# A change to a kernel

A Trainium2 kernel in raw Bass. Each change is traced through the code before it is run; then its result is given, and at the end why.

## The inputs

The reference program's inputs, by name, type and shape:

~~~text
L0_attn_x: float32 [16, 256, 128]
L0_attn_Wq: float32 [128, 1024]
L0_attn_bq: float32 [1024]
L0_attn_Wk: float32 [128, 1024]
L0_attn_bk: float32 [1024]
L0_attn_Wv: float32 [128, 1024]
L0_attn_bv: float32 [1024]
L0_attn_Wo: float32 [1024, 128]
L0_ffn_router_w: float32 [8, 128]
L0_ffn_router_b: float32 [8]
L0_ffn_gate_w: float32 [8, 512, 128]
L0_ffn_up_w: float32 [8, 512, 128]
L0_ffn_down_w: float32 [8, 128, 512]
L1_attn_w_dk: float32 [128, 128]
L1_attn_b_dk: float32 [128]
L1_attn_w_dv: float32 [128, 128]
L1_attn_b_dv: float32 [128]
L1_attn_w_uk: float32 [128, 128]
L1_attn_b_uk: float32 [128]
L1_attn_w_uv: float32 [128, 128]
L1_attn_b_uv: float32 [128]
L1_attn_w_o: float32 [128, 128]
L1_attn_b_o: float32 [128]
L1_ffn_router_w: float32 [128, 8]
L1_ffn_router_b: float32 [8]
L1_ffn_w1: float32 [8, 128, 256]
L1_ffn_b1: float32 [8, 256]
L1_ffn_w2: float32 [8, 256, 128]
L1_ffn_b2: float32 [8, 128]
L1_ffn_sw1: float32 [2, 128, 256]
L1_ffn_sb1: float32 [2, 256]
L1_ffn_sw2: float32 [2, 256, 128]
L1_ffn_sb2: float32 [2, 128]
~~~

## The kernel

This version passes the check below. Parts that the changes do not touch are left out, as marked.

~~~python
from contextlib import ExitStack
import concourse.bass as bass
from concourse import mybir
F32 = mybir.dt.float32
F32R = mybir.dt.float32r
BF16 = mybir.dt.bfloat16
U32 = mybir.dt.uint32
ALU = mybir.AluOpType
ACT = mybir.ActivationFunctionType
AX = mybir.AxisListType
P = 128
B, T = 16, 256
NT = B * T
QB = T // P
GT = 512
# ... lines 16 to 25 left out
H1, DH1 = 16, 8
E1, F1, S1 = 8, 256, 2
# ... lines 28 to 30 left out
HOT_ROWS = LOW + E0
MASKED = -(2.0 ** 120)
class Counter:
    def __init__(self, eng, sem):
        self.eng, self.sem, self.base, self.per, self.k, self.i = eng, sem, 0, 0, 0, None
    def loop(self, i, per):
        assert self.i is None
# ... lines 38 to 41 left out
    def value(self):
        v = self.base + self.k
        return v if self.i is None else self.i * self.per + v
    def done(self, ins):
        self.k += 1
        ins.then_inc(self.sem, 1)
        self.eng.wait_ge(self.sem, self.value())
    def done_apart(self, ins, spare):
        self.done(ins)
# ... lines 51 to 57 left out
def attention0(nc, ctx, g, d):
    sb = lambda name, shape, dt=F32: ctx.enter_context(nc.sbuf_tensor("a0_" + name, shape, dt))
    sem = lambda name: ctx.enter_context(nc.semaphore("a0_" + name))
    SCALE = DK0 ** -0.5
    SW = 3 * P
# ... lines 63 to 77 left out
    prob = sb("prob", [P, 2, 2, SW])
# ... lines 79 to 98 left out
    loaded_c, loaded_w, x_in = sem("loaded_c"), sem("loaded_w"), sem("x_in")
    consts, w_split = sem("consts"), sem("w_split")
    xtr_ps, xt_act, xt_done = sem("xtr_ps"), sem("xt_act"), sem("xt_done")
    qk_ps, qk_done, v_ps, v_done = sem("qk_ps"), sem("qk_done"), sem("v_ps"), sem("v_done")
    sc_ps, nmx_done, exp_done, prob_done = sem("sc_ps"), sem("nmx_done"), sem("exp_done"), sem("prob_done")
    pt_ps, pt_done, pv_ps, ot_done = sem("pt_ps"), sem("pt_done"), sem("pv_ps"), sem("ot_done")
    y_ps, res_done, xres_done = sem("y_ps"), sem("res_done"), sem("xres_done")
    var_done, rstd_done, nrm_done = sem("var_done"), sem("rstd_done"), sem("nrm_done")
    ntr_ps, nt_act, nt_done = sem("ntr_ps"), sem("nt_act"), sem("nt_done")
    init, dve_chain, pool_chain = sem("init"), sem("dve_chain"), sem("pool_chain")
    stage_in = [sem("stage_in0"), sem("stage_in1")]
    stage_free = sem("stage_free")
    x_d = d["x"].rearrange("b (q p) f -> b p q f", p=P)
    with nc.Block() as block:
        @block.sync
        def _(sp):
            sp.dma_start(xin[:], x_d[0]).then_inc(x_in, 16)
            sp.dma_start(w32[:, 0, :], d["wq"]).then_inc(loaded_w, 16)
            sp.dma_start(w32[:, 1, :], d["wk"]).then_inc(loaded_w, 16)
            sp.dma_start(bias[:], d["bqkv"]).then_inc(loaded_c, 16)
            sp.dma_start(wo[:], d["wo"].rearrange("(h p) n -> p h n", p=P)).then_inc(loaded_c, 16)
            def loads(j, last=False):
                for half in range(2):
                    i = j * 2 + half
                    sp.wait_ge(stage_free, i + 1)
                    sp.dma_start(stage[:, half, :], d["w0"][:, bass.ds(i * (W0C // 2), W0C // 2)]
                                 ).then_inc(stage_in[half], 16)
                    sp.wait_ge(xres_done, i + 2)
                    sp.wait_ge(xtr_ps, i + 1)
                    nxt = 0 if last and half else i + 1
                    sp.dma_start(xin[:], x_d[bass.ds(nxt, 1)].rearrange("a p q f -> p (a q) f")).then_inc(x_in, 16)
            with sp.Fori(0, B // 2 - 1) as j:
# ... lines 131 to 133 left out
        def _(act):
            act.dma_start(g.ident[:], d["ident"]).then_inc(loaded_c, 16)
# ... lines 136 to 138 left out
            nc.scalar.activation(wqk_h[:], w32, ACT.Copy).then_inc(w_split, 1)
            def activations():
                nc.scalar.activation(xt[:], QK[:, 0:T], ACT.Copy).then_inc(xt_act, 1)
                nc.scalar.activation(xt_h[:], QK[:, 0:T], ACT.Copy).then_inc(xt_act, 1)
            def exps(slot, h):
                for q in range(QB):
                    at = slice(0, P) if q == 0 else slice(P, SW)
                    last = nc.scalar.activation(prob[:, slot, h, at], S[:, 2 * slot + h, at], ACT.Exp,
# ... lines 147 to 155 left out
            with act.Fori(0, B) as i:
                for hp in range(HP):
# ... lines 158 to 161 left out
                    nc.scalar.activation(probt[:, hp % 2], PT[:, :, 0:SW], ACT.Copy).then_inc(pt_done, 1)
                    if hp == 2:
                        act.wait_ge(ntr_ps, i + 1)
                        nc.scalar.activation(g.xth[:, bass.ds(i * T + (PAD - T), T)], QK[:, 0:T],
                                             ACT.Copy).then_inc(nt_act, 1)
# ... lines 167 to 176 left out
            nc.scalar.activation(g.xth[:, PAD + NT - T:PAD + NT], QK[:, 0:T], ACT.Copy).then_inc(nt_act, 1)
        @block.gpsimd
        def _(pool):
# ... lines 180 to 186 left out
            with pool.Fori(0, B // 2) as j:
                for half in range(2):
# ... lines 189 to 191 left out
                    nc.gpsimd.tensor_tensor(xres[:], xin[:], one[:].unsqueeze(2).to_broadcast([P, QB, P]), ALU.mult
# ... lines 193 to 197 left out
                    nc.gpsimd.tensor_tensor(g.wh[:, at], stage[:, half, :], one[:].to_broadcast(stage[:, half, :].shape), ALU.mult).then_inc(pool_chain, 1)
                    pool.wait_ge(pool_chain, i + 1)
                    nc.gpsimd.tensor_tensor(g.wl[:, at], stage[:, half, :], g.wh[:, at].bitcast(F32),
                                            ALU.subtract).then_inc(stage_free, 1)
# ... lines 202 to 204 left out
        def _(dve):
            chain = Counter(dve, dve_chain)
            dve.wait_ge(loaded_c, 5 * 16)
            nc.vector.tensor_copy(mask[:], mask32[:]).then_inc(consts, 1)
            nc.vector.tensor_copy(identb[:], g.ident[:]).then_inc(consts, 1)
            dve.wait_ge(w_split, 1)
            nc.vector.tensor_tensor(wqk_l[:], w32, wqk_h[:].bitcast(F32), ALU.subtract).then_inc(w_split, 1)
            def activations(n):
                dve.wait_ge(xt_act, n)
                nc.vector.tensor_tensor(xt_l[:], xt[:], xt_h[:].bitcast(F32), ALU.subtract).then_inc(xt_done, 1)
            def evac_qk(hp, n):
                dve.wait_ge(qk_ps, n)
                for j in range(2):
                    last = nc.vector.tensor_scalar(qkt[:, hp % 2, j, :], QK[:, j * T:(j + 1) * T],
                                                   bias[:, j, hp % HP:hp % HP + 1], None, ALU.add)
# ... lines 220 to 224 left out
            def maxima(slot, n):
                dve.wait_ge(sc_ps, n)
                nc.vector.reduce_max(mx[:, slot, 0, :], S[:, 2 * slot:2 * slot + 2, 0:P], AX.X)
                chain.done(nc.vector.reduce_max(mx[:, slot, 1, :], S[:, 2 * slot:2 * slot + 2, P:SW], AX.X))
                nc.vector.tensor_scalar(nmx[:, slot], mx[:, slot], -SCALE, None, ALU.mult).then_inc(nmx_done, 1)
            def normalise(slot, h, n):
                dve.wait_ge(exp_done, n)
                chain.done(nc.vector.reciprocal(rl[:, slot, h, :], lsum[:, slot, h, :]))
                nc.vector.tensor_scalar(prob[:, slot, h, 0:P], prob[:, slot, h, 0:P], rl[:, slot, h, 0:1], None, ALU.mult)
                nc.vector.tensor_scalar(prob[:, slot, h, P:SW], prob[:, slot, h, P:SW], rl[:, slot, h, 1:2], None,
                                        ALU.mult).then_inc(prob_done, 1)
            def residual(n):
                dve.wait_ge(y_ps, n)
                dve.wait_ge(xres_done, n)
                chain.done(nc.vector.tensor_tensor(res[:], QK[:, 0:QB * P].rearrange("p (q n) -> p q n", q=QB), xres[:],
                                                   ALU.add))
# ... lines 241 to 246 left out
                chain.done(last)
                nc.vector.tensor_scalar(veps[:], mv[:, :, 1], EPS, None, ALU.add).then_inc(var_done, 1)
            def layernorm():
                for q in range(QB):
                    last = nc.vector.tensor_scalar(nrm[:, q, :], res[:, q, :], mv[:, q, 0:1], rstd[:, q:q + 1],
                                                   ALU.subtract, ALU.mult)
# ... lines 253 to 264 left out
            with dve.Fori(0, B) as i:
                chain.loop(i, HP * 3 + 3)
                for hp in range(HP):
# ... lines 268 to 270 left out
                    if hp == 2:
                        dve.wait_ge(nt_act, i + 1)
                        at = bass.ds(i * T + (PAD - T), T)
                        nc.vector.tensor_tensor(g.xtl[:, at], QK[:, 0:T], g.xth[:, at].bitcast(F32),
                                                ALU.subtract).then_inc(nt_done, 1)
# ... lines 276 to 290 left out
            nc.vector.tensor_tensor(g.xtl[:, PAD + NT - T:PAD + NT], QK[:, 0:T], g.xth[:, PAD + NT - T:PAD + NT].bitcast(F32),
                                    ALU.subtract).then_inc(nt_done, 1)
        @block.tensor
        def _(pe):
            def rows_to_columns(src, signal):
                for q in range(QB):
                    last = nc.tensor.transpose(QK[:, q * P:(q + 1) * P], src[:, q, :], g.ident[:])
# ... lines 298 to 334 left out
            pe.wait_ge(consts, 2)
# ... lines 336 to 341 left out
            with pe.Fori(0, B) as i:
                for hp in range(HP):
                    s = i * HP + hp
                    pe.wait_ge(prob_done, s * 2 + 2)
                    for h in range(2):
                        for t in range(3):
                            last = nc.tensor.transpose(PT[:, h, t * P:(t + 1) * P],
                                                       prob[:, hp % 2, h, t * P:(t + 1) * P], g.ident[:])
# ... lines 350 to 385 left out
def moe(nc, ctx, g, d, tag, gated):
    sb = lambda name, shape, dt=F32: ctx.enter_context(nc.sbuf_tensor(tag + name, shape, dt))
    sem = lambda name: ctx.enter_context(nc.semaphore(tag + name))
    FB = FB0 if gated else FB1
    U = (E0 if gated else E1 + S1) * FB
    WC = W0C if gated else W1C
    UP0 = F0 if gated else 0
    DN0 = 2 * F0 if gated else F1
    E = E0
    spread_at = [8 + (3 if gated else 1) * e for e in range(E)]
    D = 2 if gated else 4
    LAG = D // 2
    ROUTED = E * FB
    on_act = lambda w: gated or w % 4 != 3
    ON_ACT = sum(map(on_act, range(U)))
    leaves = lambda w: max(w - D + 1, 1) if w >= LAG else w - D + 1
    rw32 = sb("rw32", [P, P])
    rw_h, rw_l = sb("rw_h", [P, P], F32R), sb("rw_l", [P, P], F32R)
    ident_r = sb("ident_r", [P, P], F32R)
    rb = sb("rb", [P, 1])
    iota = sb("iota", [P, E])
    ROWS = HOT_ROWS
    hot32 = sb("hot32", [ROWS, E, P])
    hot = sb("hot", [ROWS, E, P], F32R)
    logit = sb("logit", [P, GT])
    lt = sb("lt", [P, GB, E])
# ... lines 412 to 417 left out
    comb2 = sb("comb2", [P, 2, GB, E])
    comb = sb("comb", [P, GB, P])
    cb = sb("cb", [ROWS, GT], F32R)
    wb = sb("wb", [P, E, GT])
# ... lines 422 to 424 left out
    if gated:
        x32, xw32 = sb("x32", [P, GT]), sb("xw32", [P, GT])
        xw_h, xw_l = sb("xw_h", [P, 2, GT], F32R), sb("xw_l", [P, 2, GT], F32R)
        one = sb("one", [P, 1])
    rt = sb("rt", [P, GT])
    stats, mv = sb("stats", [P, GB, 6]), sb("mv", [P, GB, 2])
    veps, rstd, halfs = sb("veps", [P, GB]), sb("rstd", [P, GB]), sb("halfs", [P, GB])
    nrm = sb("nrm", [P, GB, P])
    if not gated:
        b1 = sb("b1", [P, U])
        b2_32 = sb("b2_32", [ROWS, P])
        b2_h, b2_l = sb("b2_h", [ROWS, P], F32R), sb("b2_l", [ROWS, P], F32R)
        sb2 = sb("sb2", [P, S1])
# ... lines 438 to 444 stand in the diff
        "y_ps", "rt_done", "rows_ps", "var_done", "rstd_done", "nrm_done", "ntr_ps", "nt_act", "rows_free"))
    logit_ps, logit_done, lt_ps, gap_done, th_done, comb_done, ct_ps, cb_done, wb_ps, wb_done = (sem(n) for n in (
        "logit_ps", "logit_done", "lt_ps", "gap_done", "th_done", "comb_done", "ct_ps", "cb_done", "wb_ps", "wb_done"))
    stored = sem("stored")
    LOADS = 5 if gated else 8
    with nc.Block() as block:
        @block.sync
        def _(sp):
            names = [(rw32, "rw"), (rb, "rb"), (iota, "iota"), (hot32, "hot")] + (
                [] if gated else [(b1, "b1"), (b2_32, "b2"), (sb2, "sb2")])
            for tile, name in names:
                sp.dma_start(tile[:], d[tag + name] if name not in ("iota", "hot") else d[name]).then_inc(loaded, 16)
            sp.dma_start(rt[:], d["zeros"]).then_inc(loaded, 16)
            if not gated:
                sp.sem_inc(stored, 16)
                with sp.Fori(0, NG) as n:
                    sp.wait_ge(nrm_done, n + 1)
                    sp.dma_start(d["out"][bass.ds(n * GT, GT)].rearrange("(b p) f -> p b f", p=P), nrm[:]
                                 ).then_inc(stored, 16)
                sp.wait_ge(nrm_done, NG + 1)
                sp.dma_start(d["out"][NG * GT:(NG + 1) * GT].rearrange("(b p) f -> p b f", p=P), nrm[:]
                             ).then_inc(stored, 16)
                sp.wait_ge(stored, 16 * (NG + 2))
        @block.tensor
        def _(pe):
            def project(w, at, n, xw_n):
                e, f = w // FB, w % FB
                c = slice(e * WC + f * P, e * WC + (f + 1) * P)
                if n is not None:
                    pe.wait_ge(prod_done if gated else act_done, n)
                last = split_mm(nc, G[:, w % D, :], g.wh[:, c], g.wl[:, c], g.xth[:, at], g.xtl[:, at], True, True)
                if gated:
# ... lines 477 to 487 left out
            def router_logits(at, n):
                pe.wait_ge(cb_done, n)
                split_mm(nc, R, rw_h[:], rw_l[:], g.xth[:, at], g.xtl[:, at], True, True).then_inc(logit_ps, 1)
            def router_rows(n):
                pe.wait_ge(logit_done, n)
                for b in range(GB):
                    last = nc.tensor.transpose(R[:, b * P:(b + 1) * P], logit[:, b * P:(b + 1) * P], g.ident[:])
                last.then_inc(lt_ps, 1)
            def router_columns(n):
                pe.wait_ge(comb_done, n)
                for b in range(GB):
                    last = nc.tensor.transpose(R[:, b * P:(b + 1) * P], comb[:, b, :], g.ident[:])
# ... lines 500 to 508 stand in the diff
                for b in range(GB):
                    last = nc.tensor.transpose(N[:, b * P:(b + 1) * P], rt[:, b * P:(b + 1) * P], g.ident[:])
                last.then_inc(rows_ps, 1)
            def columns(n):
                pe.wait_ge(nrm_done, n)
                for b in range(GB):
                    last = nc.tensor.transpose(N[:, b * P:(b + 1) * P], nrm[:, b, :], g.ident[:])
                last.then_inc(ntr_ps, 1)
            pe.wait_ge(loaded, LOADS * 16)
            first = slice(PAD, PAD + GT)
            pe.wait_ge(consts, 2)
# ... lines 520 to 529 stand in the diff
                    w = u + D
                    project(w % U, here if w < U else ahead, n * U + u + 1, n * E + w // FB + 1)
                    if u == 0:
                        router_logits(ahead, n + 1)
                    if u == 1:
                        rows(n + 1)
                    if u == 2:
                        router_rows(n + 2)
                    if u == 5 and gated:
                        columns(n + 1)
                    if u == 6:
# ... lines 541 to 545 left out
                    if u == 0:
                        nc.tensor.matmul(Y, ident_r[:], g.xth[:, here], start=False, stop=False)
                        nc.tensor.matmul(Y, ident_r[:], g.xtl[:, here], start=False, stop=False)
                        if not gated:
                            nc.tensor.matmul(Y, b2_h[:], cb[:], start=False, stop=False)
                            nc.tensor.matmul(Y, b2_l[0:E], cb[0:E], start=False, stop=False)
                    for e in range(E):
# ... lines 553 to 555 left out
            if gated:
                columns(NG + 1)
        @block.scalar
        def _(act):
            def activate(w, k):
                act.wait_ge(up_ps, k * U + w + 1)
                looped = not isinstance(k, int)
                if gated:
# ... lines 564 to 566 left out
                elif w < ROUTED:
# ... lines 568 to 574 left out
            def high(w, k):
                if w < ROUTED:
                    act.wait_ge(prod_done, k * ROUTED + w + 1)
                else:
                    act.wait_ge(act_done, k * U + w + 1)
                if not isinstance(k, int):
                    act.wait_ge(down_ps, k * U + leaves(w))
                nc.scalar.activation(hid_h[:, w % D, :], hid[:, w % D, :], ACT.Copy).then_inc(hi_done, 1)
            def tanh(n):
                act.wait_ge(gap_done, n)
                nc.scalar.activation(th[:], gap[:], ACT.Tanh, scale=0.5).then_inc(th_done, 1)
            def spread(e, n, used):
# ... lines 587 to 593 stand in the diff
                    last = nc.scalar.activation(rt[:], Y, ACT.Copy)
                else:
                    last = nc.scalar.activation(rt[:], Y, ACT.Identity, bias=sb2m[:, 1:2])
                last.then_inc(rt_done, 1)
            def columns(at, n):
                act.wait_ge(ntr_ps, n)
                nc.scalar.activation(g.xth[:, at], N, ACT.Copy).then_inc(nt_act, 1)
            act.wait_ge(loaded, LOADS * 16)
            act.wait_ge(consts, 2)
            act.sem_inc(rt_done, 1)
            tanh(1)
            for e in range(E):
# ... lines 606 to 610 left out
            with act.Fori(0, NG) as n:
                for u in range(U):
                    for e in range(E):
                        if spread_at[e] + 1 == u:
                            spread(e, n + 2, n * E + e + 1 if gated else n * ROUTED + (e + 1) * FB)
                    if u == 4:
                        tanh(n + 2)
                    if u == 6 and gated:
# ... lines 619 to 625 left out
            if gated:
                columns(slice(NG * GT, (NG + 1) * GT), NG + 1)
        @block.gpsimd
        def _(pool):
            chain = Counter(pool, pool_chain)
            def gather_input(at):
                chain.done(nc.gpsimd.tensor_tensor(x32[:], g.xth[:, at].bitcast(F32), g.xtl[:, at].bitcast(F32), ALU.add))
            def weigh_input(e, k, free):
                pool.wait_ge(wb_done, k * E + e + 1)
                chain.done(nc.gpsimd.tensor_tensor(xw32[:], x32[:], wb[:, e, :], ALU.mult))
                if free is not None:
                    pool.wait_ge(up_ps, free)
                chain.done(nc.gpsimd.tensor_tensor(xw_h[:, e % 2, :], xw32[:], one[:].to_broadcast([P, GT]), ALU.mult))
                nc.gpsimd.tensor_tensor(xw_l[:, e % 2, :], xw32[:], xw_h[:, e % 2, :].bitcast(F32), ALU.subtract
                                        ).then_inc(xw_done, 1)
                pool.wait_ge(xw_done, k * E + e + 1)
            def weigh(w, k):
                pool.wait_ge(act_done, k * U + w + 1)
                if not isinstance(k, int):
                    pool.wait_ge(hid_done, k * U + w - D + 1)
                if w % FB == 0:
                    pool.wait_ge(wb_done, k * E + w // FB + 1)
                nc.gpsimd.tensor_tensor(hid[:, w % D, :], act_out[:, w % 2, :], wb[:, w // FB, :], ALU.mult
# ... lines 649 to 652 left out
            if gated:
                nc.gpsimd.memset(one[:], 1.0)
            nc.gpsimd.memset(halfs[:], -0.5).then_inc(consts, 1)
            if gated:
                pool.wait_ge(consts, 2)
# ... lines 658 to 662 left out
            with pool.Fori(0, NG) as n:
                if gated:
                    chain.loop(n, 2 * E + 1)
                    for e in range(1, E):
# ... lines 667 to 670 left out
                    weigh_input(0, n + 1, n * U + (E - 1) * FB)
# ... lines 672 to 678 left out
            if gated:
# ... lines 680 to 682 left out
        def _(dve):
            chain = Counter(dve, dve_chain)
            def product(w, k):
                dve.wait_ge(act_done, k * U + w + 1)
                if not isinstance(k, int):
                    dve.wait_ge(hid_done, k * U + w - 1)
                nc.vector.tensor_tensor(hid[:, w % D, :], act_out[:, w % 2, :], UP[:, w % 2, :], ALU.mult
                                        ).then_inc(prod_done, 1)
            def low(w, k):
                if on_act(w):
                    dve.wait_ge(hi_done, k * ON_ACT + sum(map(on_act, range(w + 1))))
                else:
# ... lines 695 to 698 left out
                    if not isinstance(k, int):
                        dve.wait_ge(down_ps, k * U + leaves(w))
                    chain.done(nc.vector.tensor_copy(hid_h[:, w % D, :], hid[:, w % D, :]))
                nc.vector.tensor_tensor(hid_l[:, w % D, :], hid[:, w % D, :], hid_h[:, w % D, :].bitcast(F32),
                                        ALU.subtract).then_inc(hid_done, 1)
            def router_logits(n):
                dve.wait_ge(logit_ps, n)
                nc.vector.tensor_scalar(logit[:], R, rb[:], None, ALU.add).then_inc(logit_done, 1)
            def router_top(n):
                dve.wait_ge(lt_ps, n)
                chain.done_apart(nc.vector.tensor_copy(lt[:], R.rearrange("p (b n) -> p b n", b=GB)[:, :, 0:E]), g.spare[:])
# ... lines 710 to 714 left out
                chain.done(last)
                nc.vector.tensor_copy(topf[:], topi[:, :, 0:2])
                nc.vector.tensor_tensor(gap[:], top[:, :, 0], top[:, :, 1], ALU.subtract).then_inc(gap_done, 1)
            def router_weights(n):
                dve.wait_ge(th_done, n)
                nc.vector.tensor_scalar(pr[:, 0, :], th[:], 0.5, 0.5, ALU.mult, ALU.add)
                chain.done(nc.vector.tensor_scalar(pr[:, 1, :], th[:], -0.5, 0.5, ALU.mult, ALU.add))
                for k in range(2):
                    for b in range(GB):
                        last = nc.vector.tensor_scalar(comb2[:, k, b, :], iota[:], topf[:, b, k:k + 1], pr[:, k, b:b + 1],
                                                       ALU.is_equal, ALU.mult)
                chain.done(last)
                nc.vector.tensor_tensor(comb[:, :, 0:E], comb2[:, 0], comb2[:, 1], ALU.add)
                nc.vector.tensor_tensor(comb[:, :, LOW:ROWS], comb2[:, 0], comb2[:, 1], ALU.add).then_inc(comb_done, 1)
            def router_columns(n):
                dve.wait_ge(ct_ps, n)
                chain.done(nc.vector.tensor_copy(cb[:], R[0:ROWS, :]))
                nc.vector.tensor_tensor(cb[LOW:ROWS, :], R[LOW:ROWS, :], cb[LOW:ROWS, :].bitcast(F32), ALU.subtract
                                        ).then_inc(cb_done, 1)
            def variances(n):
                dve.wait_ge(rows_ps, n)
                for b in range(GB):
                    last = nc.vector.bn_stats(stats[:, b, :], N[:, b * P:(b + 1) * P])
# ... lines 738 to 740 left out
                chain.done(last)
                nc.vector.tensor_scalar(veps[:], mv[:, :, 1], EPS, None, ALU.add).then_inc(var_done, 1)
            def normalise(n):
                dve.wait_ge(rstd_done, n)
                if not gated:
                    dve.wait_ge(stored, n * 16)
                for b in range(GB):
                    last = nc.vector.tensor_scalar(nrm[:, b, :], N[:, b * P:(b + 1) * P], mv[:, b, 0:1], rstd[:, b:b + 1],
                                                   ALU.subtract, ALU.mult)
                chain.done(last)
                dve.sem_inc(nrm_done, 1)
                if not gated:
                    dve.sem_inc(rows_free, 1)
            def columns(at, n):
                dve.wait_ge(nt_act, n)
# ... lines 756 to 775 stand in the diff
            router_weights(1)
            router_columns(1)
            if gated:
                product(0, 0)
            for w in range(LAG):
                low(w, 0)
            if gated:
                product(1, 0)
            with dve.Fori(0, NG) as n:
                chain.loop(n, U - ON_ACT + 9)
                for u in range(U):
# ... lines 787 to 796 left out
                    if u == 6 and gated:
# ... lines 798 to 802 left out
                    if gated:
# ... lines 804 to 808 left out
            if gated:
                columns(slice(NG * GT, (NG + 1) * GT), NG + 1)
def attention1(nc, ctx, g, d):
    sb = lambda name, shape, dt=F32: ctx.enter_context(nc.sbuf_tensor("a1_" + name, shape, dt))
    sem = lambda name: ctx.enter_context(nc.semaphore("a1_" + name))
    SCALE = DH1 ** -0.5
    HG = 4
    NGR = H1 // HG
    NPR = H1 // 2
    VW = 32
    WS = (E1 + S1) * W1C // B
    BT = QB * P
    prob = sb("prob", [P, 2, HG, QB * T])
# ... lines 822 to 827 stand in the diff
    wd_h, wd_l = sb("wd_h", [P, 2, P], F32R), sb("wd_l", [P, 2, P], F32R)
    wu = sb("wu", [P, 3, P])
    bias = sb("bias", [P, 4])
    buv = sb("buv", [P, P])
    cos, sin = sb("cos", [P, T]), sb("sin", [P, T])
    lat = sb("lat", [P, 2, T])
    k32, x32 = sb("k32", [P, T]), sb("x32", [P, T])
    xcos, kcos, xsin, ksin = (sb(n, [P, T]) for n in ("xcos", "kcos", "xsin", "ksin"))
    rq, rk = sb("rq", [P, T]), sb("rk", [P, T])
    qk_h, qk_l = sb("qk_h", [P, 2, T], F32R), sb("qk_l", [P, 2, T], F32R)
    q_stk = sb("q_stk", [P, 2, H1, T], F32R)
    k_stk = sb("k_stk", [P, 2, NGR, T], F32R)
    in_head = sb("in_head", [P, HG])
    v = sb("v", [P, 2, QB, H1, VW])
    mx = sb("mx", [P, QB, H1])
    mh = sb("mh", [P, QB, 2 * H1], F32R)
    nmx = sb("nmx", [P, QB, H1])
    mt = sb("mt", [P, T], F32R)
    osb = sb("osb", [P, NGR, T])
    rs = sb("rs", [P, QB, H1])
    o = sb("o", [P, QB, P])
    ot = sb("ot", [P, T])
    rt = sb("rt", [P, T])
    stats, mv = sb("stats", [P, QB, 6]), sb("mv", [P, QB, 2])
    veps, rstd, halfs = sb("veps", [P, QB]), sb("rstd", [P, QB]), sb("halfs", [P, QB])
    one = sb("one", [P, 1])
    nrm = sb("nrm", [P, QB, P])
    stage = sb("stage", [P, 2, WS])
# ... lines 856 to 861 stand in the diff
        "xsin_done", "ksin_done", "xcos_done", "kcos_done", "q_split", "k_split"))
    stack_ps, stack_act, stack_dve, s1_ps, mx_done, nmx_done, mt_ps, mt_done = (sem(n) for n in (
        "stack_ps", "stack_act", "stack_dve", "s1_ps", "mx_done", "nmx_done", "mt_ps", "mt_done"))
    st_ps, exp_done, pv_ps, osb_done = (sem(n) for n in ("st_ps", "exp_done", "pv_ps", "osb_done"))
    o_ps, o_done, ot_ps, ot_done, y_ps, rt_done, rows_ps, var_done, rstd_done, nrm_done, ntr_ps, nt_act, nt_done = (
        sem(n) for n in ("o_ps", "o_done", "ot_ps", "ot_done", "y_ps", "rt_done", "rows_ps", "var_done", "rstd_done",
# ... lines 868 to 885 stand in the diff
                    sp.wait_ge(stage_free, n + 1)
                    sp.dma_start(stage[:, half, :], d["w1"][:, bass.ds(n * WS, WS)]).then_inc(stage_in[half], 16)
        @block.tensor
        def _(pe):
            def latents(at, n):
                for j in range(2):
                    last = split_mm(nc, MISC[:, j * T:(j + 1) * T], wd_h[:, j, :], wd_l[:, j, :], g.xth[:, at],
                                    g.xtl[:, at], True, True)
                last.then_inc(lat_ps, 1)
            def keys(at, n):
                pe.wait_ge(lat_done, n)
# ... lines 897 to 899 left out
            def values(n):
# ... lines 901 to 905 left out
                nc.tensor.matmul(MISC[:, T:2 * T], small32[:, 2, :], k32[:], start=True, stop=True).then_inc(v_ps, 1)
            def stacks(groups, n):
                pe.wait_ge(q_split, n)
                pe.wait_ge(k_split, n)
                for k in groups:
                    if k >= 2:
                        pe.wait_ge((stack_act, stack_dve)[k % 2], n * 2 - 1)
                    for j in range(2):
                        out = (R0, R1)[k % 2][:, j * T:(j + 1) * T]
                        nc.tensor.matmul(out, sel[:, 2 * j, k, :], qk_h[:, j, :], start=True, stop=False)
                        last = nc.tensor.matmul(out, sel[:, 2 * j + 1, k, :], qk_l[:, j, :], start=False, stop=True)
                    last.then_inc(stack_ps, 1)
            def first_scores(h, p, n):
# ... lines 919 to 921 left out
                if h >= 2:
                    pe.wait_ge(mx_done, n * H1 + (h - 1 - H1))
                for q in range(QB):
                    last = nc.tensor.matmul((R0, R1)[h % 2][:, q * T:(q + 1) * T], q_stk[:, p, h, q * P:(q + 1) * P],
                                            k_stk[:, p, h // HG, :], start=True, stop=True)
                last.then_inc(s1_ps, 1)
            def maxima(n):
                pe.wait_ge(nmx_done, n)
                for q in range(QB):
                    last = nc.tensor.transpose(R0[0:2 * H1, q * P:(q + 1) * P], mh[:, q, :].bitcast(F32), g.ident[:])
                last.then_inc(mt_ps, 1)
            def scores(t, p):
                for h in (2 * t, 2 * t + 1):
                    for k in range(QB):
                        out = ST[:, 2 * (t % 2) + h % 2, k * T:(k + 1) * T]
                        nc.tensor.matmul(out, k_stk[:, p, h // HG, k * P:(k + 1) * P], q_stk[:, p, h, :],
# ... lines 938 to 940 left out
            def outputs(k, p, n):
                pe.wait_ge(exp_done, n * NPR + 2 * k + 2)
                pe.wait_ge(osb_done, n * NGR + k + 1)
                for b in range(QB):
                    for j in range(HG):
                        rows = slice(32 * j, 32 * j + 32)
                        last = nc.tensor.matmul(PV[rows, (k % 2) * T:(k % 2 + 1) * T], v[:, p, b, HG * k + j, :],
                                                prob[:, k % 2, j, b * T:(b + 1) * T], start=b == 0, stop=b == QB - 1,
                                                tile_position=(0, 32 * j))
                last.then_inc(pv_ps, 1)
            def tail_heads(n):
                pe.wait_ge(osb_done, n * NGR - (NGR - 1))
                for q in range(QB):
                    for k in range(NGR):
                        last = nc.tensor.transpose((R0, R1)[q][:, k * P:(k + 1) * P], osb[:, k, q * P:(q + 1) * P], g.ident[:])
                last.then_inc(o_ps, 1)
            def tail_columns(n):
                pe.wait_ge(o_done, n)
                for q in range(QB):
                    last = nc.tensor.transpose(R0[:, q * P:(q + 1) * P], o[:, q, :], g.ident[:])
                last.then_inc(ot_ps, 1)
            def tail_project(at, n):
                pe.wait_ge(ot_done, n)
                out = R1[:, 0:T]
                nc.tensor.matmul(out, wu[:, 2, :], ot[:], start=True, stop=False)
                nc.tensor.matmul(out, ident_r[:], g.xth[:, at], start=False, stop=False)
                nc.tensor.matmul(out, ident_r[:], g.xtl[:, at], start=False, stop=True).then_inc(y_ps, 1)
            def tail_rows(n):
                pe.wait_ge(rt_done, n)
                for q in range(QB):
                    last = nc.tensor.transpose(MISC[:, q * P:(q + 1) * P], rt[:, q * P:(q + 1) * P], g.ident[:])
                last.then_inc(rows_ps, 1)
            def tail_store(n):
                pe.wait_ge(nrm_done, n)
                for q in range(QB):
# ... lines 976 to 986 stand in the diff
            pe.wait_ge(v_done, 1)
            pe.wait_ge(ksin_done, 1)
            latents(columns_of(1), 2)
            maxima(1)
            keys(columns_of(1), 2)
            with pe.Fori(0, B // 2) as i:
                for p in range(2):
                    n = i * 2 + p
                    ahead, behind = columns_of(n + 2), columns_of(n - 1)
                    for t in range(NPR):
# ... lines 997 to 1041 left out
        def _(act):
# ... lines 1043 to 1050 left out
            def stacks(k, p, n):
                act.wait_ge(stack_ps, n * NGR + (k + 1 - NGR))
                for j in range(HG):
                    nc.scalar.activation(q_stk[:, p, k * HG + j, :], R0[:, 0:T], ACT.Identity, scale=in_head[:, j:j + 1])
                nc.scalar.activation(k_stk[:, p, k, :], R0[:, T:2 * T], ACT.Copy).then_inc(stack_act, 1)
            def exps(t, n):
                act.wait_ge(st_ps, n * NPR + t + 1)
                k = t // 2
                nc.scalar.activation(prob[:, k % 2, 2 * (t % 2):2 * (t % 2) + 2, :], ST[:, 2 * (t % 2):2 * (t % 2) + 2, :],
                                     ACT.Exp, scale=SCALE).then_inc(exp_done, 1)
            def outputs(k, n):
                act.wait_ge(pv_ps, n * NGR + k + 1)
                nc.scalar.activation(osb[:, k, :], PV[:, (k % 2) * T:(k % 2 + 1) * T], ACT.Copy).then_inc(osb_done, 1)
            def tail_columns(n):
                act.wait_ge(ot_ps, n)
                nc.scalar.activation(ot[:], R0[:, 0:T], ACT.Copy).then_inc(ot_done, 1)
            def tail_residual(n):
                act.wait_ge(y_ps, n)
                nc.scalar.activation(rt[:], R1[:, 0:T], ACT.Identity, bias=bias[:, 3:4]).then_inc(rt_done, 1)
            def tail_store(at, n):
# ... lines 1071 to 1077 stand in the diff
            stacks(2, 0, 1)
            latents(2)
            keys(2)
            with act.Fori(0, B // 2) as i:
                for p in range(2):
                    n = i * 2 + p
                    for t in range(NPR):
                        exps(t, n)
                        if t == 1:
                            tail_columns(n + 1)
                        if t == 2:
# ... lines 1089 to 1103 left out
        def _(pool):
            def rotate_x(at, n, count):
                if not isinstance(n, int):
                    pool.wait_ge(q_split, n - 1)
                nc.gpsimd.tensor_tensor(x32[:], g.xth[:, at].bitcast(F32), g.xtl[:, at].bitcast(F32), ALU.add
                                        ).then_inc(pool_chain, 1)
                pool.wait_ge(pool_chain, count)
                nc.gpsimd.tensor_tensor(xcos[:], x32[:], cos[:], ALU.mult).then_inc(xcos_done, 1)
            def rotate_k(n):
                pool.wait_ge(k_done, n)
                if not isinstance(n, int):
                    pool.wait_ge(k_split, n - 1)
                nc.gpsimd.tensor_tensor(kcos[:], k32[:], cos[:], ALU.mult).then_inc(kcos_done, 1)
# ... lines 1117 to 1120 left out
            nc.gpsimd.memset(halfs[:], -0.5).then_inc(consts, 1)
            pool.sem_inc(stage_free, 2)
            pool.wait_ge(loaded, LOADS * 16)
            rotate_x(columns_of(0), 1, 1)
            rotate_k(1)
            with pool.Fori(0, B // 2) as i:
                for half in range(2):
# ... lines 1128 to 1133 left out
                    nc.gpsimd.tensor_tensor(g.wh[:, at], stage[:, half, :], one[:].to_broadcast(stage[:, half, :].shape), ALU.mult).then_inc(pool_chain, 1)
                    pool.wait_ge(pool_chain, n * 2 + 3)
                    nc.gpsimd.tensor_tensor(g.wl[:, at], stage[:, half, :], g.wh[:, at].bitcast(F32),
                                            ALU.subtract).then_inc(stage_free, 1)
            power(B + 1)
        @block.vector
        def _(dve):
            chain = Counter(dve, dve_chain)
            def rotate(j, turned, sine, cosine, total, signal, n):
                chain.done(nc.vector.tensor_tensor(sine[:], turned, sin[:], ALU.mult))
                dve.sem_inc(signal[0], 1)
                dve.wait_ge(signal[1], n)
                chain.done(nc.vector.tensor_tensor(total[:], sine[:], cosine[:], ALU.add))
                chain.done(nc.vector.tensor_copy(qk_h[:, j, :], total[:]))
                nc.vector.tensor_tensor(qk_l[:, j, :], total[:], qk_h[:, j, :].bitcast(F32), ALU.subtract
# ... lines 1149 to 1152 left out
            def values(p, n):
                dve.wait_ge(v_ps, n)
                nc.vector.tensor_tensor(v[:, p, :, :, 0:DH1], MISC[:, 0:BT].rearrange("p (q h e) -> p q h e", q=QB, h=H1),
                                        buv[:].rearrange("p (a h e) -> p a h e", a=1, h=H1).to_broadcast([P, QB, H1, DH1]),
                                        ALU.add).then_inc(v_done, 1)
                rotate(1, MISC[:, T:2 * T], ksin, kcos, rk, (ksin_done, kcos_done, k_split), n)
            def stacks(k, p, n):
                dve.wait_ge(stack_ps, n * NGR + (k + 1 - NGR))
                for j in range(HG):
                    nc.vector.tensor_scalar(q_stk[:, p, k * HG + j, :], R1[:, 0:T], in_head[:, j:j + 1], None, ALU.mult)
                nc.vector.tensor_copy(k_stk[:, p, k, :], R1[:, T:2 * T]).then_inc(stack_dve, 1)
            def maxima(h, n):
                dve.wait_ge(s1_ps, n * H1 + (h + 1 - H1))
                nc.vector.reduce_max(mx[:, :, h:h + 1], (R0, R1)[h % 2].rearrange("p (q k) -> p q k", q=QB), AX.X
                                     ).then_inc(mx_done, 1)
            def negate(n):
                dve.wait_ge(mx_done, n * H1)
                nc.vector.tensor_scalar(mh[:, :, 0:H1], mx[:], -1.0, None, ALU.mult)
                chain.done(nc.vector.tensor_scalar(nmx[:], mx[:], -1.0, None, ALU.mult))
                nc.vector.tensor_tensor(mh[:, :, H1:2 * H1], nmx[:], mh[:, :, 0:H1].bitcast(F32), ALU.subtract
                                        ).then_inc(nmx_done, 1)
                dve.wait_ge(mt_ps, n)
                nc.vector.tensor_copy(mt[0:2 * H1, :], R0[0:2 * H1, 0:T]).then_inc(mt_done, 1)
            def tail_heads(n):
                dve.wait_ge(o_ps, n)
                by_head = [r.rearrange("p (h e) -> p h e", h=H1) for r in (R0, R1)]
                for q in range(QB):
                    last = nc.vector.reciprocal(rs[:, q, :], by_head[q][:, :, DH1])
                chain.done(last)
                for q in range(QB):
                    last = nc.vector.tensor_tensor(o[:, q, :].rearrange("p (h e) -> p h e", h=H1), by_head[q][:, :, 0:DH1],
                                                   rs[:, q, :].rearrange("p (h a) -> p h a", a=1).to_broadcast([P, H1, DH1]),
                                                   ALU.mult)
                last.then_inc(o_done, 1)
            def variances(n):
# ... lines 1188 to 1193 left out
                chain.done(last)
                nc.vector.tensor_scalar(veps[:], mv[:, :, 1], EPS, None, ALU.add).then_inc(var_done, 1)
            def normalise(n):
                dve.wait_ge(rstd_done, n)
                for q in range(QB):
                    last = nc.vector.tensor_scalar(nrm[:, q, :], MISC[:, q * P:(q + 1) * P], mv[:, q, 0:1], rstd[:, q:q + 1],
                                                   ALU.subtract, ALU.mult)
                last.then_inc(nrm_done, 1)
            def tail_store(at, n):
                dve.wait_ge(nt_act, n)
                nc.vector.tensor_tensor(g.xtl[:, at], MISC[:, 0:T], g.xth[:, at].bitcast(F32), ALU.subtract
                                        ).then_inc(nt_done, 1)
            nc.vector.tensor_tensor(rows[:], g.ident[:, 0:H1], g.ident[:, H1:2 * H1], ALU.add)
            chain.done(nc.vector.memset(v[:], 0.0))
            nc.vector.tensor_copy(pick[:], rows[:].rearrange("p (h a) -> p h a", a=1).to_broadcast([P, H1, P]))
            nc.vector.memset(v[:, :, :, :, DH1:DH1 + 1], 1.0)
# ... lines 1210 to 1221 stand in the diff
            stacks(3, 0, 1)
            for h in range(H1):
                maxima(h, 1)
            negate(1)
            with dve.Fori(0, B // 2) as i:
                chain.loop(i, 2 * 10)
                for p in range(2):
                    n = i * 2 + p
                    rotate_q(n + 2)
                    tail_heads(n + 1)
                    values(1 - p, n + 2)
# ... lines 1233 to 1250 left out
def layout(inputs):
# ... lines 1252 to 1258 left out
    a["ident"] = np.eye(P, dtype=np.float32)
    r = np.arange(P)
    a["iota"] = np.tile(np.arange(E0, dtype=np.float32), (P, 1))
    hot = np.zeros((HOT_ROWS, E0, P), np.float32)
    hot[np.arange(E0), np.arange(E0)] = hot[LOW + np.arange(E0), np.arange(E0)] = 1
    a["hot"] = hot
# ... lines 1265 to 1274 left out
    a["small"] = np.ascontiguousarray(np.stack([inputs["L1_attn_w_dk"], inputs["L1_attn_w_dv"], turn], axis=1))
# ... lines 1276 to 1281 left out
    sel = np.zeros((P, 4, H1 // 4, P), np.float32)
    for f in range(P):
        h, e = f // DH1, f % DH1
        for c in range(4):
            for j, high in ((0, c in (0, 2)), (1, c in (0, 1))):
                sel[f, 2 * j + (0 if high else 1), h // 4, 32 * (h % 4) + 8 * c + e] = 1
    a["sel"] = sel.reshape(P, -1)
    a["in_head"] = (r[:, None] // 32 == np.arange(4)[None, :]).astype(np.float32)
    up = np.transpose(np.concatenate([inputs["L1_ffn_w1"], inputs["L1_ffn_sw1"]]), (1, 0, 2))
    down = np.transpose(np.concatenate([inputs["L1_ffn_w2"], inputs["L1_ffn_sw2"]]).reshape(E1 + S1, FB1, P, P),
                        (2, 0, 1, 3)).reshape(P, E1 + S1, FB1 * P)
    a["w1"] = np.ascontiguousarray(np.concatenate([up, down], axis=2).reshape(P, (E1 + S1) * W1C))
# ... lines 1294 to 1300 left out
def program(nc, d, phases=PHASES):
    with ExitStack() as ctx:
# ... lines 1303 to 1308 left out
        g.ident = ctx.enter_context(nc.sbuf_tensor("ident", [P, P], F32))
# ... lines 1310 to 1317 left out
        if phases >= 3:
            with ExitStack() as c:
                weights(c, "1", (E1 + S1) * W1C)
# ... lines 1321 to 1324 left out
        if phases < PHASES:
            with nc.semaphore("dbg") as s, nc.Block() as block:
                @block.sync
                def _(sp):
                    sp.dma_start(d["dbg"][0][:, PAD:], g.xth[:, PAD:].bitcast(F32)).then_inc(s, 16)
                    sp.dma_start(d["dbg"][1][:, PAD:], g.xtl[:, PAD:].bitcast(F32)).then_inc(s, 16)
                    sp.wait_ge(s, 32)
# ... lines 1332 to 1343 left out
~~~

## The check

Each version is built for the chip and then run in the instruction-level simulator with its race detector on. The run must end, and the outputs must be finite and agree with the reference within bounds. A version can fail by a data race, a semaphore race, a deadlock, NaN or inf, wrong values, a read of memory that it has not written, or a refusal by the build. The simulator fills memory that was never written with NaN and refuses most reads of bytes that still belong to an earlier tile.

## Change 1, to the kernel above

~~~diff
--- before.py
+++ after.py
@@ -438,7 +438,7 @@
         sb2m = sb("sb2m", [P, 2])
     G, UP, Y = g.psum[:, 0:D, :], g.psum[:, 2:4, :], g.psum[:, 4, :]
     R, WB, N = g.psum[:, 5, :], g.psum[:, 6, :], g.psum[:, 7, :]
-    loaded, consts, dve_chain, act_const = sem("loaded"), sem("consts"), sem("dve_chain"), sem("act_const")
+    loaded, consts, hot_done, dve_chain = sem("loaded"), sem("consts"), sem("hot_done"), sem("dve_chain")
     up_ps, act_done, prod_done, hi_done, hid_done, down_ps, xw_done, pool_chain = (sem(n) for n in (
         "up_ps", "act_done", "prod_done", "hi_done", "hid_done", "down_ps", "xw_done", "pool_chain"))
     y_ps, rt_done, rows_ps, var_done, rstd_done, nrm_done, ntr_ps, nt_act, rows_free = (sem(n) for n in (
@@ -500,9 +500,11 @@
                 last.then_inc(ct_ps, 1)
             def spread(e, n):
                 pe.wait_ge(cb_done, n)
-                if e or not isinstance(n, int):
+                if not isinstance(n, int):
                     pe.wait_ge(wb_done, (n - 1) * E + e)
-                nc.tensor.matmul(WB, hot[:, e, :], cb[:], start=True, stop=True).then_inc(wb_ps, 1)
+                elif e >= 2:
+                    pe.wait_ge(wb_done, e - 1)
+                nc.tensor.matmul(N if isinstance(n, int) and e % 2 else WB, hot[:, e, :], cb[:], start=True, stop=True).then_inc(wb_ps, 1)
             def rows(n):
                 pe.wait_ge(rt_done, n)
                 pe.wait_ge(rows_free, n)
@@ -520,10 +522,12 @@
             split_mm(nc, R, rw_h[:], rw_l[:], g.xth[:, first], g.xtl[:, first], True, True).then_inc(logit_ps, 1)
             router_rows(1)
             router_columns(1)
+            pe.wait_ge(hot_done, 1)
             for e in range(E):
                 spread(e, 1)
             for w in range(D):
                 project(w, first, None, 1)
+            pe.wait_ge(wb_done, E)
             with pe.Fori(0, NG) as n:
                 here, ahead = bass.ds(n * GT + PAD, GT), bass.ds(n * GT + (PAD + GT), GT)
                 for u in range(U):
@@ -587,7 +591,7 @@
                 act.wait_ge(wb_ps, (n - 1) * E + e + 1)
                 if used is not None:
                     act.wait_ge(xw_done if gated else prod_done, used)
-                nc.scalar.activation(wb[:, e, :], WB, ACT.Copy).then_inc(wb_done, 1)
+                nc.scalar.activation(wb[:, e, :], N if used is None and e % 2 else WB, ACT.Copy).then_inc(wb_done, 1)
             def residual(n):
                 act.wait_ge(down_ps, n)
                 if gated:
@@ -756,20 +760,20 @@
                 nc.vector.tensor_tensor(g.xtl[:, at], N, g.xth[:, at].bitcast(F32), ALU.subtract).then_inc(rows_free, 1)
             nc.vector.memset(comb[:], 0.0)
             dve.wait_ge(loaded, LOADS * 16)
+            chain.done(nc.vector.tensor_copy(rw_h[:], rw32[:]))
+            nc.vector.tensor_tensor(rw_l[:], rw32[:], rw_h[:].bitcast(F32), ALU.subtract).then_inc(consts, 1)
+            nc.vector.tensor_copy(ident_r[:], g.ident[:])
+            if not gated:
+                nc.vector.tensor_copy(b2_h[:], b2_32[:])
+                chain.done(nc.vector.tensor_tensor(sb2m[:, 0:1], sb2[:, 0:1], sb2[:, 1:2], ALU.add))
+                nc.vector.tensor_tensor(b2_l[:], b2_32[:], b2_h[:].bitcast(F32), ALU.subtract)
+                nc.vector.tensor_scalar(sb2m[:, 1:2], sb2m[:, 0:1], 1.0 / S1, None, ALU.mult)
             if not gated:
                 for part in (g.wh, g.wl):
                     for e in range(E, E + S1):
                         c = part[:, e * WC + DN0:(e + 1) * WC]
                         nc.vector.tensor_scalar(c, c.bitcast(F32), 1.0 / S1, None, ALU.mult)
-            nc.vector.tensor_copy(rw_h[:], rw32[:])
-            nc.vector.tensor_copy(ident_r[:], g.ident[:])
-            chain.done(nc.vector.tensor_copy(hot[:], hot32[:]))
-            if not gated:
-                nc.vector.tensor_copy(b2_h[:], b2_32[:])
-                chain.done(nc.vector.tensor_tensor(sb2m[:, 0:1], sb2[:, 0:1], sb2[:, 1:2], ALU.add))
-                nc.vector.tensor_tensor(b2_l[:], b2_32[:], b2_h[:].bitcast(F32), ALU.subtract)
-                nc.vector.tensor_scalar(sb2m[:, 1:2], sb2m[:, 0:1], 1.0 / S1, None, ALU.mult)
-            nc.vector.tensor_tensor(rw_l[:], rw32[:], rw_h[:].bitcast(F32), ALU.subtract).then_inc(consts, 1)
+            nc.vector.tensor_copy(hot[:], hot32[:]).then_inc(hot_done, 1)
             dve.sem_inc(rows_free, 1)
             router_logits(1)
             router_top(1)
@@ -822,6 +826,7 @@
     sel = sb("sel", [P, 4, NGR, P], F32R)
     pick = sb("pick", [P, H1, P], F32R)
     rows = sb("rows", [P, H1])
+    warm = sb("warm", [P, HG])
     small32 = sb("small32", [P, 3, P])
     rot = sb("rot", [P, P], F32R)
     ident_r = sb("ident_r", [P, P], F32R)
@@ -856,6 +861,7 @@
     ST = g.psum[:, 0:4, :]
     R0, R1, PV, MISC = (g.psum[:, k, :] for k in (4, 5, 6, 7))
     loaded, consts, dve_chain, pool_chain = sem("loaded"), sem("consts"), sem("dve_chain"), sem("pool_chain")
+    sel_in, sel_done = sem("sel_in"), sem("sel_done")
     lat_ps, lat_done, k_ps, k_done, v_ps, v_done = (sem(n) for n in (
         "lat_ps", "lat_done", "k_ps", "k_done", "v_ps", "v_done"))
     xsin_done, ksin_done, xcos_done, kcos_done, q_split, k_split = (sem(n) for n in (
@@ -868,18 +874,18 @@
                          "nrm_done", "ntr_ps", "nt_act", "nt_done"))
     stage_in = [sem("stage_in0"), sem("stage_in1")]
     stage_free = sem("stage_free")
-    LOADS = 10
+    LOADS = 9
     def columns_of(n):
         return bass.ds(n * T + PAD, T)
     with nc.Block() as block:
         @block.sync
         def _(sp):
-            flat = prob[:].rearrange("p a h t -> p (a h t)")
-            for dst, src in ((flat[:, 0:H1 * P], d["sel"]), (small32[:], d["small"]),
+            for dst, src in ((small32[:], d["small"]),
                              (wu[:, 0, :], d["w_uk"]), (wu[:, 1, :], d["w_uv"]), (wu[:, 2, :], d["w_o"]),
                              (bias[:], d["a1_bias"]), (buv[:], d["b_uv"].partition_broadcast(P)),
                              (cos[:], d["cos"]), (sin[:], d["sin"]), (in_head[:], d["in_head"])):
                 sp.dma_start(dst, src).then_inc(loaded, 16)
+            sp.dma_start(prob[:].rearrange("p a h t -> p (a h t)")[:, 0:H1 * P], d["sel"]).then_inc(sel_in, 16)
             with sp.Fori(0, B // 2) as j:
                 for half in range(2):
                     n = j * 2 + half
@@ -976,11 +982,12 @@
                     last = nc.tensor.transpose(MISC[:, q * P:(q + 1) * P], nrm[:, q, :], g.ident[:])
                 last.then_inc(ntr_ps, 1)
             pe.wait_ge(loaded, LOADS * 16)
-            pe.wait_ge(consts, 3)
+            pe.wait_ge(consts, 2)
             at = columns_of(0)
             latents(at, 1)
             keys(at, 1)
             values(1)
+            pe.wait_ge(sel_done, 1)
             stacks(range(NGR), 1)
             for h in range(H1):
                 first_scores(h, 0, 1)
@@ -1071,7 +1078,8 @@
                 act.wait_ge(ntr_ps, n)
                 nc.scalar.activation(g.xth[:, at], MISC[:, 0:T], ACT.Copy).then_inc(nt_act, 1)
             act.wait_ge(loaded, LOADS * 16)
-            act.wait_ge(consts, 3)
+            act.wait_ge(consts, 2)
+            nc.scalar.activation(warm[:], in_head[:], ACT.Exp)
             latents(1)
             keys(1)
             stacks(0, 0, 1)
@@ -1210,12 +1218,13 @@
             nc.vector.memset(osb[:], 1.0)
             nc.vector.memset(mt[:].bitcast(F32), 0.0).then_inc(osb_done, 1)
             dve.wait_ge(loaded, LOADS * 16)
-            flat = prob[:].rearrange("p a h t -> p (a h t)")
-            nc.vector.tensor_copy(sel[:].rearrange("p a k n -> p (a k n)"), flat[:, 0:H1 * P]).then_inc(consts, 1)
             nc.vector.tensor_copy(wd_h[:], small32[:, 0:2, :])
             nc.vector.tensor_copy(ident_r[:], g.ident[:])
             chain.done(nc.vector.tensor_copy(rot[:], small32[:, 2, :]))
             nc.vector.tensor_tensor(wd_l[:], small32[:, 0:2, :], wd_h[:].bitcast(F32), ALU.subtract).then_inc(consts, 1)
+            dve.wait_ge(sel_in, 16)
+            nc.vector.tensor_copy(sel[:].rearrange("p a k n -> p (a k n)"),
+                                  prob[:].rearrange("p a h t -> p (a h t)")[:, 0:H1 * P]).then_inc(sel_done, 1)
             rotate_q(1)
             values(0, 1)
             stacks(1, 0, 1)
~~~

### Trace

1. Hunks in order.
 - moe semaphores: `act_const` goes, `hot_done` comes.
 - moe PE `spread`: the prologue alternates `WB` (bank 6) and `N` (bank 7), with new `wb_done` thresholds.
 - moe PE prologue: adds `pe.wait_ge(hot_done, 1)` and `pe.wait_ge(wb_done, E)`.
 - moe ACT `spread`: reads `N` for odd e when `used is None`.
 - moe DVE prologue: the `rw_h`/`rw_l` pair moves first with `consts`. Then come `ident_r`, the `b2`/`sb2m` work, the `g.wh`/`g.wl` scaling, and `hot` with `hot_done`.
 - attention1: adds tile `warm`, semaphores `sel_in` and `sel_done`, and sets `LOADS` from 10 to 9. The `sel` DMA moves last onto its own semaphore.
 - attention1 PE: `consts` 3 to 2, and a `sel_done` wait before `stacks`.
 - attention1 ACT: `consts` 3 to 2, and a `warm` Exp.
 - attention1 DVE: the `sel` copy moves after `wd_l`.

2. Removed name. No printed line uses `act_const` after its declaration. Most of the ACT prologue is printed: it waits on `loaded` and `consts`, then does `act.sem_inc(rt_done, 1)`. Lines 606 to 610 are left out and could in principle name it. The printed lines show no use.

3. PE `spread` in the prologue, n = 1, E = 8. Here e=0 writes bank 6 with no wait, and e=1 writes bank 7 with no wait. Then e=2 writes bank 6 after `wb_done` >= 1 (e=0 copied), e=3 writes bank 7 after >= 2 (e=1 copied), and e=7 writes bank 7 after >= 6 (e=5 copied). Each matmul therefore waits for the copy of the previous tenant of its own bank. The ACT copy of e waits on `wb_ps` >= e+1. While ACT reads bank 6 for e=0, PE may write bank 7; these are different banks, and the Trainium skill's PSUM page puts a collision on one bank and quadrant. Suspicion closed.

4. Do both sides choose the same bank? PE tests `isinstance(n, int) and e % 2`; ACT tests `used is None and e % 2`. The loop call on ACT is `spread(e, n + 2, n * E + e + 1 if gated else ...)`, so `used` is never None there. The PE loop uses a non-int n, as `columns_of`-style loop values do. The loop begins at group 2, with `wb_ps` threshold (n+1)*8+e+1, so exactly eight copies belong to the ACT prologue. The PE prologue calls `spread(e, 1)`. The ACT prologue call itself is in lines 606 to 610, left out; with no earlier consumer of `wb` to wait for, `used` has nothing to name. The two tests agree on what is printed.

5. Bank 7 afterwards. The first other writer is `rows(n + 1)` at u == 1, with transposes into `N`. The copy of e=7 might still be running after the prologue. `pe.wait_ge(wb_done, E)` before the loop needs 8, so e=7 has been copied. DVE reads `N` only after `rows_ps`. For bank 6, the loop's first spread uses n+1 or later and waits for `(n - 1) * E + e`, at least 8 for e=0. That form is unchanged.

6. Can the wait for 8 hang? PE has by then issued all spreads and D projects. A gated project needs `xw_done` 1, from `weigh_input(0, ...)`, which needs `wb_done` 1 and `x32`. `wb_done` 1 follows from the first spread. If ACT activates between copies it needs `up_ps` up to D, and those projects precede the new wait. ACT needs no PE instruction from inside the loop to finish copy 8. No cycle.

7. moe DVE prologue. `chain.done(tensor_copy(rw_h))` waits for completion, then `rw_l` reads `rw_h` and increments `consts`. Pool's `halfs` gives the other, so `consts` still reaches 2. PE's next use is `split_mm(nc, R, rw_h[:], rw_l[:] ...)`, both ready. In the ungated case `b2_h` is followed by `chain.done(... sb2m[:, 0:1] ...)`, and only then do `b2_l` and `sb2m[:, 1:2]` read. The Trainium skill's Vector page warns that a same-engine read after write needs a semaphore; the chain wait sits between both pairs. On completion order the skill's PSUM page calls VectorE strict FIFO, so the later increment covers `b2_h`. The count of `chain.done` stays one gated and two ungated, so a loop base derived from it does not move.

8. Values written after `consts` now: `ident_r`, `b2_h`, `b2_l`, `sb2m`, the scaled shared columns of `g.wh`/`g.wl`, and `hot`. Who reads them early? PE reads `g.wh` first in `project`, `ident_r` and `b2` inside the loop, and `hot` in `spread`. All stand after `pe.wait_ge(hot_done, 1)`, whose increment is on the last DVE instruction of that group. Before it, `router_rows` and `router_columns` use `g.ident`, `logit` and `comb` only.

9. ACT has no `hot_done` wait and reads `sb2m[:, 1:2]` in `residual`. That follows `act.wait_ge(down_ps, n)`, and PE raises `down_ps` only after its own `hot_done` wait, so the order is transitive. The first `rt_done` comes from `act.sem_inc`, not from a residual. Pool waits for `consts` 2 for its own `one`, whose memset precedes `halfs`; it reads nothing moved.

10. Does DVE reach `hot_done` before PE needs it without a loop? `hot` precedes `router_logits(1)` on DVE, and `hot_done` depends only on loads. PE's `logit_ps` depends on `consts` alone. Closed.

11. attention1 loads. The list is now small32, three `wu`, bias, buv, cos, sin, in_head: nine, giving 144 = 9*16. `sel_in` has one DMA and one wait of 16, so no other increment can fill it.

12. The scratch in `prob`. `H1 * P` = 2048 of 2*4*512 = 4096 elements. The DMA writes, and DVE copies after `dve.wait_ge(sel_in, 16)`. ACT's `exps` overwrite later. Could an exp precede the copy? An exp waits for `st_ps`, from PE `scores`, which read `q_stk`/`k_stk` and stand after `pe.wait_ge(sel_done, 1)`. `sel_done` is on the copy that reads `prob`. Closed.

13. `consts` in attention1: Pool `halfs` 1 and `wd_l` 1 give 2, where the old 3 included `sel`. PE before `sel_done` runs latents (`wd_h`, `wd_l`), keys and values. The printed values line reads `small32` and `k32`; `rot` and `wd_h` were issued before `wd_l`, and `chain.done(rot)` covers both. `pick`, `osb` and `mt` come earlier on the same queue. On PE `sel` appears in printed code only in `stacks`; lines 897 to 905 are partly left out.

14. Any cycle at `sel_done`? DVE reaches it before `rotate_q(1)` and needs only DMAs with no condition and its own earlier work. PE values may depend on DVE rotations, which come after that copy and need no stack. Closed.

15. `warm`: ACT Exp of `in_head` [P,4] into [P,4], after `loaded` 144. Inputs are 0 or 1, so outputs are 1 or 2.718. Nothing reads it; it adds 16 bytes per partition. The next ACT work touches other tiles. Two new semaphores in attention1 join about forty-five.

16. Forecast: no fault found. The riskiest new access is the odd spread into bank 7, later reused by `rows`; `pe.wait_ge(wb_done, E)` closes it. Second is `sb2m` on ACT, closed by `down_ps` behind `hot_done`. What remains open lies in left-out lines: a use of `act_const`, the ACT prologue call, and the space total.

Verdict before the run: it passes the check (chance of passing: 89 in 100).

### Result

The version passed the check.

## Why change 1 passed

A near version failed with a semaphore race:

~~~text
SemaphoreRace: Activation (I-1737) waits for semaphore $136 m0_consts >= 2, which can be met by Pool (I-2116) (incremented it to 1), DVE (I-2296) (incremented it to 2) and also by DVE (I-2296) (incremented it to 2), DVE (I-2298) (incremented it to 3): on hardware the wait may pass after either.
~~~

From that version to this one:

~~~diff
--- before.py
+++ after.py
@@ -439,5 +439,5 @@
     G, UP, Y = g.psum[:, 0:D, :], g.psum[:, 2:4, :], g.psum[:, 4, :]
     R, WB, N = g.psum[:, 5, :], g.psum[:, 6, :], g.psum[:, 7, :]
-    loaded, consts, dve_chain, act_const = sem("loaded"), sem("consts"), sem("dve_chain"), sem("act_const")
+    loaded, consts, hot_done, dve_chain = sem("loaded"), sem("consts"), sem("hot_done"), sem("dve_chain")
     up_ps, act_done, prod_done, hi_done, hid_done, down_ps, xw_done, pool_chain = (sem(n) for n in (
         "up_ps", "act_done", "prod_done", "hi_done", "hid_done", "down_ps", "xw_done", "pool_chain"))
@@ -523,5 +523,5 @@
             router_rows(1)
             router_columns(1)
-            pe.wait_ge(consts, 3)
+            pe.wait_ge(hot_done, 1)
             for e in range(E):
                 spread(e, 1)
@@ -774,5 +774,5 @@
                         c = part[:, e * WC + DN0:(e + 1) * WC]
                         nc.vector.tensor_scalar(c, c.bitcast(F32), 1.0 / S1, None, ALU.mult)
-            nc.vector.tensor_copy(hot[:], hot32[:]).then_inc(consts, 1)
+            nc.vector.tensor_copy(hot[:], hot32[:]).then_inc(hot_done, 1)
             dve.sem_inc(rows_free, 1)
             router_logits(1)
~~~

The change lets the first router work start before `hot` is ready, so readiness is signalled in two stages. The easiest place to break was the counting on `consts` in `moe`. Its printed increments are two: Pool's `nc.gpsimd.memset(halfs[:], -0.5).then_inc(consts, 1)` and DVE's on `rw_l`. `act.wait_ge(consts, 2)` and `pe.wait_ge(consts, 2)` therefore need both. The late signal has its own semaphore: `nc.vector.tensor_copy(hot[:], hot32[:]).then_inc(hot_done, 1)`, met by `pe.wait_ge(hot_done, 1)`.

The near version put that third increment on `consts`. Its message says Activation I-1737, waiting for `m0_consts` >= 2, can be met by Pool I-2116 plus DVE I-2296, or by DVE I-2296 and I-2298. By the code, those DVE increments are likely the ones on `rw_l` and `hot`. On the second route the wait passes without Pool's `halfs`. The deciding rule comes from the message: a wait must not be satisfiable by different sets of increments.

attention1 follows the same pattern: `sel_done` is separate, and `consts` drops to two increments with waits at 2. The bank 7 spreads are closed separately by `wb_done` >= e - 1 and then by `pe.wait_ge(wb_done, E)`.

On a chip. No chip run of this version is shown, and a pass in the simulator leaves that open.

The trace in hindsight. The forecast was right. Steps 7, 8 and 13 carried it, but step 7 says only that "`consts` still reaches 2"; it never asks whether a third increment could replace Pool's, the fault the near version shows.

Step 10 is false: "PE's `logit_ps` depends on `consts` alone". PE also stands behind `pe.wait_ge(loaded, LOADS * 16)`. No cycle follows.

Step 5 is false in "uses n+1 or later" with "at least 8": argument n+1 gives (1-1)*8+0 = 0 at n = 0; 8 needs n+2, as in ACT's printed call. PE's call is left out.

Steps 2, 4 and 13 lean partly on left-out lines. In step 7, strict FIFO queues covering `b2_h` is an inference. The pass settles, for the simulator, the doubts about `act_const`, the prologue call and space.

To carry over. When part of a raw Bass setup is signalled later than the rest, check that each wait on the shared setup semaphore still needs every increment that it counts; a later increment on that semaphore can stand in for another engine's when it is ordered neither after the wait nor after the increments that the wait counts, and a separate semaphore avoids this.
